# A change to a kernel

A Trainium2 kernel in raw Bass. Each change is traced through the code before it is run; then its result is given, and at the end why.

## The inputs

The reference program's inputs, by name, type and shape:

~~~text
x: float32 [2, 1024, 256]
ctx_1024: float32 [2, 77, 256]
mask_BxS2_if1: int32 [2, 77]
L0_attn_qW: float32 [4, 64, 64]
L0_attn_qb: float32 [4, 64]
L0_attn_kW: float32 [4, 64, 64]
L0_attn_kb: float32 [4, 64]
L0_attn_vW: float32 [4, 64, 64]
L0_attn_vb: float32 [4, 64]
L0_attn_oW: float32 [4, 64, 64]
L0_attn_ob: float32 [4, 64]
L0_attn_J: float32 [256]
L0_xattn_W0: float32 [256, 256]
L0_xattn_W1: float32 [256, 256]
L0_ffn_w1: float32 [8, 256, 1024]
L0_ffn_b1: float32 [8, 1024]
L0_ffn_w2: float32 [8, 1024, 256]
L0_ffn_b2: float32 [8, 256]
L1_attn_A_param: float32 [256]
L1_attn_B_vec: float32 [256]
L1_attn_C_vec: float32 [256]
L1_attn_D_vec: float32 [256]
L1_attn_W_proj: float32 [256, 256]
L1_attn_b_proj: float32 [256]
L1_attn_gamma: float32 [256]
L1_attn_beta: float32 [256]
L1_xattn_Wq: float32 [256, 256]
L1_xattn_bq: float32 [256]
L1_xattn_Wk: float32 [256, 256]
L1_xattn_bk: float32 [256]
L1_xattn_Wv: float32 [256, 256]
L1_xattn_bv: float32 [256]
L1_xattn_Wo: float32 [256, 256]
L1_xattn_bo: float32 [256]
L1_ffn_w_gate: float32 [768, 256]
L1_ffn_w_up: float32 [768, 256]
L1_ffn_w_down: float32 [256, 768]
~~~

## The kernel

This version passes the check below. Parts that the changes do not touch are left out, as marked.

~~~python
from contextlib import ExitStack
import concourse.bass as bass
import numpy as np
from concourse import mybir
F32 = mybir.dt.float32
F16 = mybir.dt.float16
I16 = mybir.dt.int16
U16 = mybir.dt.uint16
I32 = mybir.dt.int32
ACT = mybir.ActivationFunctionType
ALU = mybir.AluOpType
AX = mybir.AxisListType
MAXABS = bass.bass_isa.ReduceOp.absmax
P = 128
B, L, D = 2, 1024, 256
T = B * L // P
TB = T // B
KD = D // P
H, DH = 16, 16
NP = H // 2
UN = B * NP
NQ = 4
DQ = D // NQ
LC = 77
E, FF = 8, 1024
FT = FF // P
TE = T // E
I1, IC = 768, 768 // P
HC = H // KD
NC5 = -(-HC * LC // P)
BLK = 32
G4 = T // 4
LN_EPS = 1e-5
QUAT_EPS = 1e-6
QK_UP = 64.0
MAGIC = 12582912.0
QMAX = 32767.0
FMIN = float(np.finfo(np.float32).min)
NEGATIVE = {(1, 0), (2, 0), (3, 0), (2, 1), (3, 2), (1, 3)}
MEM_X, FFN_X, CONV_X, XA_X, QFF_X = range(0, 5 * G4, G4)
CONV_N = (CONV_X, CONV_X + 1, CONV_X + 2, CONV_X + 4)
XA_N = (CONV_X + 3, XA_X + 1, XA_X + 2, XA_X + 3)
# ... lines 43 to 48 stand in the diff
REST = H4 * LC - 2 * P
CHUNK = (0, P, 2 * P, 2 * P + 2 * REST, 3 * P + 2 * REST)
ROWS = (P, P, 2 * REST, P, P)
PAIRED = (0, 3, 1, 4, 2)
# ... lines 53 to 58 stand in the diff
SI_DVE = (0, 2, 4)
G2_AT = 17
X_TOP_AT = 3
UI_FIRST = (slice(0, 512), slice(512, T * P))
FINAL = ((0, 4), (4, 4), (8, 4), (12, 2), (14, 2))
def decoder(nc, a, out):
    w_kept = nc.dram_tensor("w_kept", (P, 18, D), F32, kind="Internal").ap()
    with ExitStack() as ctx:
        sems = {}
        def sem(name):
            if name not in sems:
                sems[name] = ctx.enter_context(nc.semaphore(name))
            return sems[name]
        WORDS = 53200
        arena = ctx.enter_context(nc.sbuf_tensor("arena", [P, WORDS], F32))
        PS = ctx.enter_context(nc.psum_tensor("banks", [P, 8, 512], F32))
        class Bump:
            def __init__(self, at, end):
                self.at, self.end = at, end
            def __call__(self, *shape, dt=F32):
                n = int(np.prod(shape))
                words = n if dt in (F32, I32) else (n + 1) // 2
# ... lines 81 to 91 left out
        X = keep(T, D)
        ident = keep(P)
# ... lines 94 to 105 left out
        xmax = keep(T)
# ... lines 107 to 115 left out
        Wq4 = low(KD, 4, D)
        bq4 = low(4, D)
        wraw = low(4, NQ, DQ)
        braw = low(4, NQ, DQ)
# ... lines 120 to 146 left out
        for _ in range(4):
# ... lines 148 to 151 left out
        QKH = att(2, UN, TB, 2, 2 * DH, dt=F16)
        VV = att(UN, TB, 2 * DH)
        QS = [att(TB, 2, 4, DH, dt=F16) for _ in range(2)]
        KS = [att(TB, 2, 4, DH, dt=F16) for _ in range(2)]
        QT = [att(L, dt=F16) for _ in range(2)]
        KT = [att(L, dt=F16) for _ in range(2)]
        PT = [att(2, 2, 512) for _ in range(2)]
        VS = [att(TB, 2, 32) for _ in range(2)]
        xTs = [att(KD, P) for _ in range(2)]
# ... lines 161 to 163 left out
        qk_sb = [prj(2, NQ, DQ) for _ in range(3)]
        sq = [prj(2 * D) for _ in range(2)]
        qn = [prj(2, NQ, DQ) for _ in range(2)]
        n2 = [prj(2, DQ) for _ in range(2)]
        nrm = [prj(2, DQ) for _ in range(2)]
        a5 = at(16384, 20480)
        ATT = [a5(2, D) for _ in range(2)]
        OT = [a5(2, KD, P) for _ in range(2)]
        rden = [a5(NP, 4) for _ in range(2)]
        mid = at(16384, 24576)
        hT = [mid(FT, TE * P) for _ in range(2)]
        b2b = mid(E, D)
        l1raw = [mid(KD, D) for _ in range(4)]
        XT = at(24576)(KD, T * P)
        zz = at(28672)
        ms = at(12288, 16384)
        memT = [[ms(512) for _ in range(G4)] for _ in range(2)]
        memE = [zz(4, LC) for _ in range(G4)]
        ctxR = zz(B, KD, HC, LC)
        memS = [zz(3, 4) for _ in range(4)]
# ... lines 184 to 202 left out
        qTx = [e0(KD, 512) for _ in range(2)]
# ... lines 204 to 211 left out
        Ex = [e2(HC, LC) for _ in range(3)] + [Ex3]
# ... lines 213 to 215 left out
        UF = f1(IC, T * P)
        GF = f1(IC, T * P)
        f2 = at(24576)
        ui = f2(IC, T * P, dt=I16)
        gi = f2(IC, T * P, dt=I16)
        si = [f2(T * P, dt=U16) for _ in range(2)]
        ones_row = l0x_late(P)
        spent = Bump(5000, 5000 + 2 * KD * I1)(T * P)
        f4 = at(24576 + IC * T * P)
        g_signed = [f4(IC, P, dt=I16) for _ in range(4)]
        u_signed = [f4(IC, P, dt=I16) for _ in range(4)]
# ... lines 227 to 230 left out
        def bank(n, dt=F32):
            v = PS[:, n, :]
            return v if dt == F32 else v.bitcast(dt)
# ... lines 234 to 236 left out
        def _(sp):
# ... lines 238 to 241 left out
            for g in range(G4):
                sp.dma_start(X[:, 4 * g:4 * g + 4, :], xf[:, 4 * g:4 * g + 4, :]).then_inc(sem(f"x_in{g}"), 16)
                if g == 0:
                    for m, b in enumerate(("qb", "kb", "vb", "ob")):
                        sp.dma_start(braw[:, m].rearrange("p w o -> p (w o)"),
                                     row(a["L0_attn_" + b].rearrange("w o -> (w o)")).to_broadcast([P, D])).then_inc(sem("quat_b_in"), 16)
# ... lines 248 to 255 left out
            sp.dma_start(keepm.bitcast(I32), a["mask_BxS2_if1"].rearrange("b l -> (b l)").rearrange("(a n) -> a n", a=1)
                         .to_broadcast([P, B * LC])).then_inc(sem("mem_in"), 16)
# ... lines 258 to 264 left out
            def turned(u):
# ... lines 266 to 268 left out
                if u >= 2:
                    sp.wait_ge(sem("qk_done"), 2 * TB * (u - 1))
                sp.dma_start(QT[u % 2].rearrange("p (k n) -> p k n", k=TB), QS[u % 2].rearrange("p k h s d -> p k (h s d)"),
# ... lines 272 to 275 left out
                sp.dma_start(KT[u % 2].rearrange("p (k n) -> p k n", k=TB), KS[u % 2].rearrange("p k h s d -> p k (h s d)"),
# ... lines 277 to 291 left out
            for i, w in enumerate(("L1_attn_b_proj", "L1_attn_gamma", "L1_attn_beta", "L1_xattn_bo")):
                sp.dma_start(bc1[:, i], row(a[w]).to_broadcast([P, D])).then_inc(sem("l1_w_in"), 16)
            sp.dma_start(bvb, row(a["L1_xattn_bv"]).to_broadcast([P, D])).then_inc(sem("l1_w_in"), 16)
            sp.dma_start(b2b.rearrange("p e d -> p (e d)"), row(a["L0_ffn_b2"].rearrange("e d -> (e d)")).to_broadcast([P, E * D])).then_inc(sem("ffn_b_in"), 16)
# ... lines 296 to 314 left out
        def _(pool):
            pool.memset(ident, 0.0).then_inc(sem("const"), 1)
            pool.memset(ctxv.rearrange("p b d -> p (b d)"), 0.0).then_inc(sem("ctx_zeroed"), 1)
            pool.wait_ge(sem("const"), 1)
            pool.affine_select(out=ident, in_=ident, compare_op=ALU.not_equal, fill=1.0, base=0,
                               pattern=[[-1, P]], channel_multiplier=1).then_inc(sem("const"), 1)
            pool.wait_ge(sem("const"), 2)
            pool.tensor_copy(ident16, ident).then_inc(sem("const"), 1)
            pool.memset(ones, 1.0).then_inc(sem("const"), 1)
            pool.memset(qeps, QUAT_EPS / QK_UP ** 2).then_inc(sem("const"), 1)
            pool.memset(expo, -0.5).then_inc(sem("const"), 1)
            pool.memset(minus_magic, -MAGIC).then_inc(sem("magic"), 1)
            pool.memset(Gm.rearrange("p b l -> p (b l)"), 0.0).then_inc(sem("const"), 1)
            for w in range(2):
                pool.memset(VS[w].rearrange("p t h w -> p (t h w)"), 0.0).then_inc(sem("const"), 1)
            def ln_power(step, n, at=0):
                pool.wait_ge(sem("ln_stat"), step + 1)
                pool.tensor_scalar(veps[:, at:at + n], mv[:, at:at + n, 1], LN_EPS, None, ALU.add).then_inc(sem("ln_eps"), 1)
                pool.wait_ge(sem("ln_eps"), step + 1)
                pool.tensor_tensor(rstd[:, at:at + n], veps[:, at:at + n], expo[:, at:at + n], ALU.pow).then_inc(sem("ln_rstd"), 1)
            def low_part(t):
                pool.wait_ge(sem("qn"), t + 1)
                pool.wait_ge(sem("qk_hi"), t + 1)
                u0 = NP * (t // TB)
                src = qn[t % 2].rearrange("p m c d -> p m (c d)").rearrange("p m (u w) -> p m u w", u=NP)
                for m in range(2):
                    hi, lo = (QKH[:, m, u0:u0 + NP, t % TB, part, :] for part in range(2))
# ... lines 342 to 348 stand in the diff
                pool.wait_ge(sem("n2_half"), t + 1)
                if t >= 2:
                    pool.wait_ge(sem("nrm"), t - 1)
# ... lines 352 to 357 stand in the diff
                                         bq4[:, 3:4, :].to_broadcast([P, 4, D]), ALU.add)
                ins.then_inc(sem("x_plus_bo"), 1)
            for q in range(8):
                ln_power(LN_A + q, 2, 2 * (q % 2))
            for hop in range(2):
                for g in range(G4):
                    pool.memset(memT[hop][g], 0.0).then_inc(sem("memT_zeroed"), 1)
            for g in range(G4):
                ln_power(LN_B + g, 4, 4 * (g % 2))
            pool.memset(hmask, 1.0).then_inc(sem("l1_mask"), 1)
            pool.wait_ge(sem("l1_mask"), 1)
            pool.affine_select(out=hmask, in_=hmask, compare_op=ALU.is_ge, fill=0.0, base=0,
                               pattern=[[-DH, HC]], channel_multiplier=1).then_inc(sem("l1_mask"), 1)
            pool.wait_ge(sem("l1_mask"), 2)
            pool.affine_select(out=hmask, in_=hmask, compare_op=ALU.is_ge, fill=0.0, base=DH - 1,
                               pattern=[[DH, HC]], channel_multiplier=-1).then_inc(sem("l1_mask"), 1)
            pool.memset(vmask, 1.0).then_inc(sem("l1_mask"), 1)
            pool.wait_ge(sem("l1_mask"), 4)
            for n, (i0, i1) in enumerate(((0, 3), (3, NC5))):
                pool.affine_select(out=vmask[:, i0:i1], in_=vmask[:, i0:i1], compare_op=ALU.is_ge, fill=0.0, base=CHUNK[i0],
                                   pattern=[[P, i1 - i0], [-LC, HC]], channel_multiplier=1).then_inc(sem("l1_mask"), 1)
# ... lines 379 to 382 left out
            for e in range(E):
                pool.wait_ge(sem("xg_tr"), FFN_X + e // 2 + 1)
                pool.tensor_tensor(X[:, 2 * e:2 * e + 2, :], X[:, 2 * e:2 * e + 2, :],
                                   b2b[:, e:e + 1, :].to_broadcast([P, 2, D]), ALU.add).then_inc(sem("x_plus_b2"), 1)
            def x_plus_bproj(g):
                pool.wait_ge(sem("ln_c"), 2 * g + 2 if g < 2 else E)
                pool.tensor_tensor(XB3[g], X[:, 4 * g:4 * g + 4, :], bc1[:, 0:1, :].to_broadcast([P, 4, D]), ALU.add).then_inc(sem("x3_plus"), 1)
            def x_plus_beta(g):
                pool.tensor_tensor(XG[g], X[:, 4 * g:4 * g + 4, :], bc1[:, 2:3, :].to_broadcast([P, 4, D]), ALU.add).then_inc(sem("x3_plus"), 1)
# ... lines 392 to 402 left out
            def x_plus_bo(g):
                pool.wait_ge(sem("xg_tr"), XA_N[g] + 1)
                pool.tensor_tensor(X[:, 4 * g:4 * g + 4, :], X[:, 4 * g:4 * g + 4, :],
                                   bc1[:, 3:4, :].to_broadcast([P, 4, D]), ALU.add).then_inc(sem("x_plus_box"), 1)
            def weights(n):
                pool.wait_ge(sem("xa_rs"), n + 1)
                pool.tensor_tensor(Ex[n % 4], Ex[n % 4], rdx[:, n % 4, :, None].to_broadcast([P, HC, LC]), ALU.mult).then_inc(sem("xa_w"), 1)
# ... lines 410 to 435 left out
        def _(act):
            act.dma_start(Jb, row(a["L0_attn_J"]).to_broadcast([P, D])).then_inc(sem("j_in"), 16)
# ... lines 438 to 442 left out
            for c in (1, 3):
                for o in range(NQ):
                    ins = act.activation(Wq4[64:128, c // 2, :, DQ * o:DQ * o + DQ], wraw[64:128, :, c ^ o, :], ACT.Copy, scale=sgn(c, o))
            ins.then_inc(sem("quat_w_upper"), 1)
            def x_evac(t):
                act.wait_ge(sem("x_tr"), t + 1)
                if t >= 2:
                    act.wait_ge(sem("v_mm"), t - 1)
                act.activation(xTs[t % 2], bank(t % 2)[:, 0:KD * P].rearrange("p (k n) -> p k n", k=KD), ACT.Copy).then_inc(sem("xT"), 1)
            def v_evac(t):
                act.wait_ge(sem("v_mm"), t + 1)
                act.activation(VV[:, NP * (t // TB):NP * (t // TB) + NP, t % TB, :],
                               bank(3 + 2 * (t % 2))[:, 0:D].rearrange("p (u w) -> p u w", u=NP), ACT.Copy).then_inc(sem("v_evac"), 1)
            def square(t):
                act.wait_ge(sem("qk_biased"), t + 1)
                if t >= 2:
                    act.wait_ge(sem("n2"), t - 1)
                act.activation(sq[t % 2], qk_sb[t % 3].rearrange("p m c d -> p (m c d)"), ACT.Square).then_inc(sem("sq"), 1)
            def norm(t):
                act.wait_ge(sem("n2"), t + 1)
                if t >= 2:
                    act.wait_ge(sem("qn"), t - 1)
                act.activation(nrm[t % 2].rearrange("p m d -> p (m d)"), n2[t % 2].rearrange("p m d -> p (m d)"), ACT.Sqrt,
                               scale=1.0 / QK_UP ** 2, bias=qeps).then_inc(sem("nrm"), 1)
            def high(t):
                act.wait_ge(sem("qn"), t + 1)
                u0 = NP * (t // TB)
                act.activation(QKH[:, :, u0:u0 + NP, t % TB, 0, :],
# ... lines 471 to 485 stand in the diff
                    n = 2 * (TB * u + kt) + half
                    act.wait_ge(sem("qk_done"), n + 1)
                    if half == 0 and TB * u + kt >= 2:
                        act.wait_ge(sem("pv_done"), TB * u + kt - 1)
                    act.activation(PT[kt % 2][:, half], PS[:, 2 * (n % 3):2 * (n % 3) + 2, :], ACT.Exp,
                                   scale=DH ** -0.5 / QK_UP ** 2).then_inc(sem("exp_done"), 1)
            act.activation(jred, jred, ACT.Exp)
            for u in range(UN):
                for kt in range(TB):
                    exps(u, kt)
            for q in range(8):
                act.wait_ge(sem("at_tr"), q + 1)
                if q >= 2:
                    act.wait_ge(sem("wo_mm"), q - 1)
                act.activation(OT[q % 2].rearrange("p h k n -> p (h k n)"), bank(4 + q % 2), ACT.Copy).then_inc(sem("oT"), 1)
            def xT_evac(n, g, b0=0):
                act.wait_ge(sem("xg_tr"), n + 1)
                act.activation(XT[:, :, 512 * g:512 * g + 512], PS[:, b0:b0 + 2, :], ACT.Copy).then_inc(sem("xgT"), 1)
            def l1_weight(n):
                act.wait_ge(sem("l1_wtr"), n + 1)
# ... lines 506 to 638 left out
            for c in range(IC):
                if c == 0:
                    act.wait_ge(sem("f_u_scale"), 1)
                for part in UI_FIRST if c == 0 else (slice(0, T * P),):
                    act.activation(ui[:, c, part], UF[:, c, part], ACT.Abs, scale=sc[:, 26:27]).then_inc(sem("f_ui"), 1)
# ... lines 644 to 656 left out
            for t in range(T):
# ... lines 658 to 660 left out
                if t + 4 < T:
                    f_signed(t + 4)
        @block.vector
        def _(dve):
            chain = [0]
            def link(ins):
                chain[0] += 1
                ins.then_inc(sem("dve_chain"), 1)
                dve.wait_ge(sem("dve_chain"), chain[0])
            dve.wait_ge(sem("j_in"), 16)
            link(dve.tensor_scalar(Jk, Jb, float(1 / (2 * np.pi)), MAGIC, ALU.mult, ALU.add))
            link(dve.tensor_scalar(Jk, Jk, MAGIC, None, ALU.subtract))
            link(dve.scalar_tensor_tensor(Jb, Jk, -6.28125, Jb, ALU.mult, ALU.add))
            link(dve.scalar_tensor_tensor(Jb, Jk, -float(2 * np.pi - 6.28125), Jb, ALU.mult, ALU.add))
            dve.tensor_scalar(Jb, Jb, 3.1415925, -3.1415925, ALU.min, ALU.max).then_inc(sem("j_red"), 1)
            dve.wait_ge(sem("quat_w_in"), 16 * 8)
            for c in (0, 2):
                for o in range(NQ):
                    ins = dve.tensor_scalar(Wq4[0:64, c // 2, :, DQ * o:DQ * o + DQ], wraw[0:64, :, c ^ o, :], sgn(c, o), None, ALU.mult)
            ins.then_inc(sem("quat_w"), 1)
            dve.wait_ge(sem("quat_b_in"), 16 * 4)
            for n, c in enumerate((1, 2, 3)):
                for o in range(NQ):
                    dst = bq4[:, :, DQ * o:DQ * o + DQ]
                    ins = dve.scalar_tensor_tensor(dst, braw[:, :, c ^ o, :], sgn(c, o), dst if n else braw[:, :, o, :], ALU.mult, ALU.add)
# ... lines 686 to 689 left out
            def mask():
                dve.wait_ge(sem("mem_in"), 16 * 5)
                link(dve.tensor_scalar(maskb.rearrange("p b l -> p (b l)"), keepm.bitcast(I32), 0.0, FMIN, ALU.is_equal, ALU.mult))
                dve.tensor_scalar(keepm, maskb.rearrange("p b l -> p (b l)"), 0.0, None, ALU.is_equal).then_inc(sem("mem_mask"), 1)
            def biased(t):
                dve.wait_ge(sem("qk_mm"), t + 1)
                if t >= 3:
                    dve.wait_ge(sem("sq"), t - 2)
                    dve.wait_ge(sem("qn"), t - 2)
                dve.tensor_tensor(qk_sb[t % 3].rearrange("p m c d -> p (m c d)"), bank(2 + 2 * (t % 2)), bq4[:, 0:2].rearrange("p m d -> p (m d)"),
                                  ALU.add).then_inc(sem("qk_biased"), 1)
            def normed(t):
                dve.wait_ge(sem("nrm"), t + 1)
                if t >= 2:
                    dve.wait_ge(sem("qk_lo"), t - 1)
                link(dve.reciprocal(nrm[t % 2], nrm[t % 2]))
                dve.wait_ge(sem("qk_biased"), t + 1)
                dve.tensor_tensor(qn[t % 2], qk_sb[t % 3], nrm[t % 2][:, :, None, :].to_broadcast([P, 2, NQ, DQ]), ALU.mult).then_inc(sem("qn"), 1)
            def low_part(t):
                dve.wait_ge(sem("qn"), t + 1)
                u0 = NP * (t // TB)
                src = qn[t % 2].rearrange("p m c d -> p m (c d)").rearrange("p m (u w) -> p m u w", u=NP)
                hi, lo = (QKH[:, :, u0:u0 + NP, t % TB, part, :] for part in range(2))
                link(dve.tensor_copy(hi, src))
# ... lines 714 to 719 stand in the diff
                    dve.wait_ge(sem("v_evac"), TB)
                    dve.wait_ge(sem("qk_lo"), TB)
                    dve.tensor_scalar(bq4[:, 2], bq4[:, 2], ec, None, ALU.mult)
                    for v in range(2):
                        ins = dve.tensor_scalar(VS[v][:, :, :, DH:DH + 1], ones[:, 0:1, None, None].to_broadcast([P, TB, 2, 1]), ec, None, ALU.mult)
                    link(ins)
                if u >= 2:
                    dve.wait_ge(sem("q_turned"), 16 * (u - 1))
                for s in range(4):
                    ins = dve.tensor_copy(QS[w][:, :, :, s, :], QKH[:, 0, u, :, s // 2, :].rearrange("p t (h d) -> p t h d", h=2))
                ins.then_inc(sem("qs"), 1)
                if u >= 2:
                    dve.wait_ge(sem("k_turned"), 16 * (u - 1))
                for s in range(4):
                    ins = dve.tensor_copy(KS[w][:, :, :, s, :], QKH[:, 1, u, :, s % 2, :].rearrange("p t (h d) -> p t h d", h=2))
                ins.then_inc(sem("ks"), 1)
                if u >= 2:
                    dve.wait_ge(sem("pv_done"), TB * (u - 1))
                for h in range(2):
                    bias = bq4[:, 2, 2 * DH * (u % NP) + DH * h:2 * DH * (u % NP) + DH * h + DH]
                    ins = dve.scalar_tensor_tensor(VS[w][:, :, h, 0:DH], VV[:, u, :, DH * h:DH * h + DH], ec,
                                                   bias[:, None, :].to_broadcast([P, TB, DH]), ALU.mult, ALU.add)
                ins.then_inc(sem("vs"), 1)
            def quantised(n, part):
                s6 = slice(6 * n, 6 * n + 6)
                w = wq[:, s6].rearrange("p k (j i) -> p (k j) i", i=BLK)
                wi = wint[:, s6].rearrange("p k (j i) -> p (k j) i", i=BLK)
                s, r = (v[:, s6].rearrange("p k j -> p (k j)") for v in (wsc, wrc))
                if part == 0:
                    dve.wait_ge(sem(("w_gate_raw", "w_up_raw", "w_down_raw")[n]), 16)
                    link(dve.tensor_reduce(s, w, AX.X, ALU.max, apply_absolute_value=True))
                    link(dve.tensor_scalar(s, s, float(np.float32(1) / np.float32(7)), 1e-12, ALU.mult, ALU.max))
                elif part == 1:
                    link(dve.reciprocal(r, s))
# ... lines 754 to 768 stand in the diff
                    dve.wait_ge(sem("mem_ctx_tr"), 1)
                    dve.tensor_copy(ctxT, bank(6)[:, 0:KD * B * LC].rearrange("p (k l) -> p k l", k=KD)).then_inc(sem("mem_ctxT"), 1)
                    dve.wait_ge(sem("vec_tr"), 1)
                    dve.tensor_copy(vecT, bank(7)[:, 0:E * FT + 6 * KD]).then_inc(sem("vec_T"), 1)
                if t == 6:
                    dve.wait_ge(sem("mem_mask"), 1)
                    for k in range(KD):
                        dve.wait_ge(sem("mem_cw_mm"), k + 1)
                        dve.tensor_tensor(CWT[:, k], bank(6 + k)[:, 0:2 * B * LC].rearrange("p (i l) -> p i l", i=2),
                                          keepm[:, None, :].to_broadcast([P, 2, B * LC]), ALU.mult).then_inc(sem("mem_cw"), 1)
# ... lines 779 to 792 stand in the diff
                view, n = tiles
                for j in range(n):
                    ins = dve.bn_stats(bstat[:, at + j, :], view(j))
                link(ins)
                for j in range(n):
                    ins = dve.bn_aggr(mv[:, at + j, :], bstat[:, at + j, :])
                return ins
            def normalise(src, dst, n, at=0):
                for j in range(n):
                    ins = dve.tensor_scalar(dst(j), src(j), mv[:, at + j, 0:1], rstd[:, at + j:at + j + 1], ALU.subtract, ALU.mult)
                return ins
            def pair(q):
                t = TB * (q // 4) + q % 4
                return lambda j: X[:, t + 4 * j, :]
            for q in range(8 + 3):
                if q < 8:
                    dve.wait_ge(sem("o_tr"), q + 1)
                    if q >= 2:
                        dve.wait_ge(sem("at_tr"), q - 1)
                    o = PS[:, 2 * (q % 2):2 * (q % 2) + 2, :].rearrange("p a b -> p (a b)").rearrange("p (u j w) -> p u j w", u=NP, j=4)
                    link(dve.reciprocal(rden[q % 2], o[:, :, :, DH]))
                    for half in range(2):
                        ins = dve.tensor_tensor(ATT[q % 2][:, half].rearrange("p (u h d) -> p u h d", u=NP, h=2),
                                                o[:, :, half::2, 0:DH], rden[q % 2][:, :, half::2, None].to_broadcast([P, NP, 2, DH]), ALU.mult)
                    ins.then_inc(sem("att"), 1)
                if 2 <= q < 8 + 2:
                    r = q - 2
                    t = TB * (r // 4) + r % 4
# ... lines 821 to 823 left out
                    link(dve.tensor_tensor(xv, bank(6 + r % 2).rearrange("p (h d) -> p h d", h=2), xv, ALU.add))
# ... lines 825 to 829 left out
            def mem_scores(hop, g):
# ... lines 831 to 834 left out
                link(dve.tensor_tensor(e, bank(2 + g).rearrange("p (j l) -> p j l", j=4)[:, :, 0:LC],
                                       maskb[:, g // 2:g // 2 + 1, :].to_broadcast([P, 4, LC]), ALU.add))
                link(dve.tensor_reduce(m[:, 0], e, AX.X, ALU.max))
                dve.tensor_tensor(e, e, m[:, 0, :, None].to_broadcast([P, 4, LC]), ALU.subtract).then_inc(sem("mem_d"), 1)
            def mem_weights(hop, g):
                dve.wait_ge(sem("mem_e"), G4 * hop + g + 1)
                e, m = memE[g], memS[g]
                link(dve.tensor_reduce(m[:, 1], e, AX.X, ALU.add))
                link(dve.reciprocal(m[:, 2], m[:, 1]))
                dve.tensor_tensor(e, e, m[:, 2, :, None].to_broadcast([P, 4, LC]), ALU.mult).then_inc(sem("mem_w"), 1)
            def mem_residual(g):
# ... lines 846 to 848 left out
                dve.scalar_tensor_tensor(xv.rearrange("p t d -> p (t d)"), xv.rearrange("p t d -> p (t d)"), 2.0,
                                         PS[:, b0:b0 + 2, :].rearrange("p a b -> p (a b)"), ALU.mult, ALU.add).then_inc(sem("mem_y"), 1)
# ... lines 851 to 862 left out
            for b in range(B):
                dve.tensor_copy(ctxR[:, b], ctxT[:, :, None, LC * b:LC * b + LC].to_broadcast([P, KD, HC, LC])).then_inc(sem("ctx_rep"), 1)
# ... lines 865 to 870 left out
            for c in range(KD):
                dve.wait_ge(sem("l1_k_mm"), 1)
                link(dve.tensor_scalar(kTx, bank(6)[:, D * c:D * c + B * LC], bkT[:, c:c + 1], -DH ** -0.5, ALU.add, ALU.mult))
# ... lines 874 to 877 left out
            for n, i in enumerate((4, 0, 1, 2, 3)):
                rows = ROWS[i]
                dve.wait_ge(sem("l1_v_mm"), n + 1)
                for b in range(B):
                    link(dve.tensor_tensor(vtmp.rearrange("p k d -> p (k d)")[0:rows, 0:D], bank(V_BANK[i])[0:rows, D * b:D * b + D], bvb[0:rows], ALU.add))
                    for k in range(KD):
                        ins = dve.tensor_tensor(Vx[0:rows, b, k, i].rearrange("p (h d) -> p h d", h=HC),
                                                vtmp.rearrange("p k d -> p (k d)")[0:rows, P * k:P * k + P].rearrange("p (h d) -> p h d", h=HC),
                                                vmask[0:rows, i, :, None].to_broadcast([rows, HC, DH]), ALU.mult)
# ... lines 887 to 889 left out
            for k in range(KD):
                dve.memset(Apow[:, k, 0:1], 1.0)
                ins = dve.tensor_tensor_scan(Apow[:, k, 1:L], sc[:, 20 + k:21 + k].to_broadcast([P, L - 1]),
                                             ones.to_broadcast([P, L - 1]), 1.0, ALU.mult, ALU.mult)
# ... lines 894 to 897 left out
            def convolved(n, part):
# ... lines 899 to 901 left out
                if part == 0:
# ... lines 903 to 906 left out
                    link(dve.tensor_tensor_scan(r, ones.to_broadcast([P, L]), z, 0.0, ALU.mult, ALU.add))
                else:
                    link(dve.tensor_tensor(z, r, CBrev[:, k, :], ALU.mult))
                    dve.scalar_tensor_tensor(r, xt, convD[:, k:k + 1], z, ALU.mult, ALU.add).then_inc(sem("conv"), 1)
            dve.sem_inc(sem("ffn_y_free"), 2)
            def expert_stats(e, at=0):
# ... lines 913 to 915 left out
                dve.tensor_tensor(xv, bank(4 + e % 2).rearrange("p (t d) -> p t d", t=2), xv, ALU.add).then_inc(sem("ffn_y_free"), 1)
# ... lines 917 to 932 left out
            def conv_out(g):
# ... lines 934 to 937 left out
                dve.tensor_tensor(xb.rearrange("p t d -> p (t d)"), PS[:, b0:b0 + 2, :].rearrange("p a b -> p (a b)"),
                                  xb.rearrange("p t d -> p (t d)"), ALU.add).then_inc(sem("proj_y"), 1)
# ... lines 940 to 942 left out
            def conv_affine(g, part):
                if part == 0:
# ... lines 945 to 947 left out
                for j in range(4):
                    xb = XB3[g][:, j, :]
                    if part == 0:
                        ins = dve.scalar_tensor_tensor(xb, xb, mv[:, j, 0:1], bc1[:, 1, :], ALU.subtract, ALU.mult)
                    else:
                        ins = dve.scalar_tensor_tensor(X[:, 4 * g + j, :], xb, rstd[:, j:j + 1], XG[g][:, j, :], ALU.mult, ALU.add)
# ... lines 954 to 976 left out
            def denom(n):
                dve.wait_ge(sem("xa_e"), n + 1)
                sums = mxs[:, 32 + 8 * (n % 4):40 + 8 * (n % 4)]
                link(dve.tensor_reduce(sums, Ex[n % 4], AX.X, ALU.add))
                dve.reciprocal(rdx[:, n % 4, :], sums).then_inc(sem("xa_rs"), 1)
            def residual(g, half):
# ... lines 983 to 986 left out
                dve.tensor_tensor(xv, bank(6 + half), xv, ALU.add).then_inc(sem("xa_y"), 1)
# ... lines 988 to 1031 left out
            def scale(src, dst, factor):
                link(dve.tensor_scalar(sc[:, dst:dst + 1], sc[:, src:src + 1], factor, None, ALU.mult))
                link(dve.tensor_scalar(sc[:, dst:dst + 1], sc[:, dst:dst + 1], float(np.float32(1) / np.float32(QMAX)), 1e-12, ALU.mult, ALU.max))
                link(dve.reciprocal(sc[:, dst + 2:dst + 3], sc[:, dst:dst + 1]))
            def magnitude(dst, src):
                return dve.tensor_reduce(dst, src, AX.X, ALU.max, apply_absolute_value=True)
# ... lines 1038 to 1044 left out
            for g in range(G4):
                dve.wait_ge(sem("xgT"), QFF_X + g + 1)
                for k in ((slice(0, 1), slice(1, 2)) if g == 0 else (slice(0, KD),)):
                    xt = XT[:, k, 512 * g:512 * g + 512]
                    link(dve.tensor_scalar(xt, xt, sc[:, 22:23], MAGIC, ALU.mult, ALU.add))
                    dve.tensor_scalar(xt, xt, MAGIC, None, ALU.subtract).then_inc(sem("xq"), 1)
# ... lines 1051 to 1098 left out
            for c in range(IC):
                for n, part in enumerate(UI_FIRST if c == 0 else (slice(0, T * P),)):
                    q = c + 1 if c else n
                    dve.wait_ge(sem("f_ui"), q + 1)
                    ins = dve.tensor_tensor_reduce(spent[:, part], gi[:, c, part], ui[:, c, part], 1.0, 0.0, ALU.mult, ALU.max, accum_out=xmax[:, 8 + q:9 + q])
# ... lines 1104 to 1115 left out
            def f_round(t):
                o = UF[:, :, P * t:P * t + P]
                dve.wait_ge(sem("f_o"), t + 1)
                dve.tensor_scalar(o, o, sc[:, 34:35], MAGIC, ALU.mult, ALU.add).then_inc(sem("f_round"), 1)
                if t + 2 < T:
# ... lines 1121 to 1123 left out
            for i, (t, n) in enumerate(FINAL):
# ... lines 1125 to 1127 left out
                dve.scalar_tensor_tensor(xv, PS[:, t % 8 // 2:(t % 8 + n) // 2, :].rearrange("p a b -> p (a b)"), sc[:, 33:34], xv,
                                         ALU.mult, ALU.add).then_inc(sem("down_y"), 1)
                dve.wait_ge(sem("down_y"), i + 1)
                stats((view, n)).then_inc(sem("ln_stat"), 1)
                for q in range(t + 8, min(t + 12, T)):
# ... lines 1133 to 1136 left out
        def _(pe):
            pe.wait_ge(sem("const"), 9)
            def x_turn(t):
                pe.wait_ge(sem(f"x_in{t // 4}"), 16)
                if t >= 2:
                    pe.wait_ge(sem("xT"), t - 1)
                for k in range(KD):
                    mm = pe.transpose(bank(t % 2)[:, P * k:P * k + P], X[:, t, P * k:P * k + P], ident)
                mm.then_inc(sem("x_tr"), 1)
            def project(t):
                pe.wait_ge(sem("xT"), t + 1)
                if t >= 2:
                    pe.wait_ge(sem("qk_biased"), t - 1)
                    pe.wait_ge(sem("v_evac"), t - 1)
                pb = 2 + 2 * (t % 2)
                for k in range(KD):
                    mm = pe.matmul(bank(pb), xTs[t % 2][:, k], Wq4[:, k, 0:2, :].rearrange("p m d -> p (m d)"), start=(k == 0), stop=(k == KD - 1))
                mm.then_inc(sem("qk_mm"), 1)
                for k in range(KD):
                    mm = pe.matmul(bank(pb + 1)[:, 0:D], xTs[t % 2][:, k], Wq4[:, k, 2, :], start=(k == 0), stop=(k == KD - 1))
                mm.then_inc(sem("v_mm"), 1)
            def scores(n):
                u, kt, half = n // (2 * TB), n // 2 % TB, n % 2
                if n % (2 * TB) == 0:
                    pe.wait_ge(sem("q_turned"), 16 * u + 16)
                    pe.wait_ge(sem("k_turned"), 16 * u + 16)
                if n >= 3:
                    pe.wait_ge(sem("exp_done"), n - 2)
                for h in range(2):
                    mm = pe.matmul(bank(2 * (n % 3) + h), KT[u % 2][64 * h:64 * h + 64, P * kt:P * kt + P],
                                   QT[u % 2][64 * h:64 * h + 64, 512 * half:512 * half + 512], start=True, stop=True)
                mm.then_inc(sem("qk_done"), 1)
            def values(u, kt):
                w = u % 2
                pe.wait_ge(sem("exp_done"), 2 * (TB * u + kt) + 2)
                if kt == 0:
                    pe.wait_ge(sem("vs"), u + 1)
                    if u >= 1:
                        pe.wait_ge(sem("o_evac"), u)
                for h in range(2):
                    for half in range(2):
                        j = 2 * h + half
# ... lines 1179 to 1195 stand in the diff
                    pe.wait_ge(sem("mem_in"), 16 * 5)
                    for k in range(KD):
                        for b in range(B):
                            mm = pe.transpose(bank(6)[:, B * LC * k + LC * b:B * LC * k + LC * b + LC], ctxv[0:LC, b, P * k:P * k + P], ident[0:LC, 0:LC])
                    mm.then_inc(sem("mem_ctx_tr"), 1)
                    pe.wait_ge(sem("vec_in"), 16 * 7)
                    nv = E * FT + 6 * KD
                    pe.transpose(bank(7)[:, 0:nv], vraw[0:nv, :], ident[0:nv, 0:nv]).then_inc(sem("vec_tr"), 1)
                if t == 5:
                    pe.wait_ge(sem("mem_ctxT"), 1)
                    pe.wait_ge(sem("vec_T"), 1)
                    for k in range(KD):
                        for hop in range(2):
                            for m in range(KD):
                                mm = pe.matmul(bank(6 + k)[:, B * LC * hop:B * LC * hop + B * LC], Wmem[:, hop, m, P * k:P * k + P], ctxT[:, m, :],
                                               start=(m == 0), stop=(m == KD - 1))
                        mm.then_inc(sem("mem_cw_mm"), 1)
                if t == 7:
                    pe.wait_ge(sem("mem_cw"), KD)
                    for b in range(B):
                        for k in range(KD):
# ... lines 1217 to 1224 stand in the diff
                attn_unit(u)
            def out_turn(q):
                b, i = q // 4, q % 4
                if q == 0:
                    pe.wait_ge(sem("o_evac"), UN)
                if q >= 2:
                    pe.wait_ge(sem("att"), q - 1)
                for n in range(NP):
                    mm = pe.transpose(PS[:, 2 * (q % 2) + n // 4, P * (n % 4):P * (n % 4) + P], OSB[:, NP * b + n, P * i:P * i + P], ident)
                mm.then_inc(sem("o_tr"), 1)
            def att_turn(q):
                pe.wait_ge(sem("att"), q + 1)
                if q >= 2:
                    pe.wait_ge(sem("oT"), q - 1)
                for n in range(4):
                    mm = pe.transpose(bank(4 + q % 2)[:, P * n:P * n + P], ATT[q % 2][:, n // 2, P * (n % 2):P * (n % 2) + P], ident)
                mm.then_inc(sem("at_tr"), 1)
            def out_proj(q):
                pe.wait_ge(sem("oT"), q + 1)
                if q >= 2:
                    pe.wait_ge(sem("ln_stat"), LN_A + q - 1)
                for half in range(2):
                    for k in range(KD):
                        mm = pe.matmul(bank(6 + q % 2)[:, D * half:D * half + D], OT[q % 2][:, half, k], Wq4[:, k, 3, :], start=(k == 0), stop=(k == KD - 1))
# ... lines 1249 to 1257 left out
            def x_group_turn(ready, n, turn, g, b0=0, lag=0):
# ... lines 1259 to 1261 left out
                for k in range(KD):
                    for j in range(4):
                        mm = pe.transpose(bank(b0 + k)[:, P * j:P * j + P], X[:, 4 * g + j, P * k:P * k + P], ident)
                mm.then_inc(sem("xg_tr"), 1)
            def l1_turn(n):
# ... lines 1267 to 1271 left out
                src = l1raw[n] if n < 4 else WoRaw
                for k in range(KD):
                    for m in range(KD):
                        mm = pe.transpose(bank(6 + n % 2)[:, D * k + P * m:D * k + P * m + P], src[:, m, P * k:P * k + P], ident)
# ... lines 1276 to 1291 left out
            def mem_turn(hop, g):
# ... lines 1293 to 1296 left out
                for j in range(4):
                    mm = pe.transpose(bank(g % 2)[0:LC, P * j:P * j + P], memE[g][:, j, :], ident)
# ... lines 1299 to 1410 left out
            def x_turn4(g):
# ... lines 1412 to 1418 left out
                for k in range(KD):
                    for j in range(4):
                        mm = pe.transpose(bank(6 + k)[:, P * j:P * j + P], X[:, 4 * g + j, P * k:P * k + P], ident)
# ... lines 1422 to 1442 left out
            def p_turn(n):
# ... lines 1444 to 1447 left out
                for c, i in enumerate(PAIRED):
                    mm = pe.transpose(PS[0:ROWS[i], 4 + c // 4, P * (c % 4):P * (c % 4) + P], e[:, CHUNK[i]:CHUNK[i] + ROWS[i]], ident)
# ... lines 1450 to 1480 left out
            def wq_turn(n):
# ... lines 1482 to 1487 left out
                for j in range(4):
                    i = 4 * (n % 3) + j
                    if w < 2:
                        k, c = i // IC, i % IC
                        src = wraw1[:, IC * w + c, P * k:P * k + P]
                    else:
                        c, k = i // KD, i % KD
                        src = wraw1[:, 12:18].rearrange("p (k c) d -> p k (c d)", k=KD)[:, k, P * c:P * c + P]
                    mm = pe.transpose(bank(n % 2)[:, P * j:P * j + P], src, ident)
# ... lines 1497 to 1542 left out
            def x_top():
                pe.wait_ge(sem("x_amax"), 1)
                pe.transpose(bank(2)[0:1, 0:P], sc[:, 0:1], ident).then_inc(sem("x_amax_row"), 1)
# ... lines 1546 to 1568 left out
            for t in range(T):
# ... lines 1570 to 1595 left out
~~~

## The check

Each version is built for the chip and then run in the instruction-level simulator with its race detector on. The run must end, and the outputs must be finite and agree with the reference within bounds. A version can fail by a data race, a semaphore race, a deadlock, NaN or inf, wrong values, a read of memory that it has not written, or a refusal by the build. The simulator fills memory that was never written with NaN and refuses most reads of bytes that still belong to an earlier tile.

## Change 1, to the kernel above

~~~diff
--- before.py
+++ after.py
@@ -43,6 +43,8 @@
 LN_A, LN_B, LN_C, LN_E, LN_F = 0, 8, 8 + G4, 8 + 3 * G4 + E, 9 + 4 * G4 + E
 LN_CN = tuple(range(LN_C, LN_C + E - 2)) + (LN_C + E, LN_C + E + 3)
 LN_DN = (LN_CN[6] - 2, LN_CN[6] - 1, LN_CN[7] - 2, LN_CN[7] - 1) + tuple(range(LN_CN[7] + 1, LN_E))
+HT = 10
+LATE = T - HT
 UX = T * KD
 AHEAD = 3
 H4 = HC // 2
@@ -53,6 +55,7 @@
 V_BANK = (4, 5, 6, 7, 7)
 VALUES_IN = {None: (6, slice(0, 512)), 0: (6, slice(0, 256)), 1: (2, slice(256, 512))}
 XA_LN = {5: (LN_DN[4],), 7: (LN_DN[5],), 9: (LN_DN[6],), 12: (LN_DN[7],), 17: (LN_E,), 23: (LN_E + 1,), 30: (LN_E + 2,)}
+RSQRT_SEED = 0x5F3759DF
 MATRICES = (1, 2, 0)
 WQ_AT = {UX - 2: (0, 1), UX - 1: (2,)}
 WQ_LAST = ((4, 5), (6, 7), (8,), ())
@@ -342,7 +345,7 @@
                     ins = pool.tensor_tensor(lo, src[:, m], hi, ALU.subtract)
                 ins.then_inc(sem("qk_lo"), 1)
             pool.wait_ge(sem("quat_b"), 1)
-            for t in range(T):
+            for t in range(HT):
                 pool.wait_ge(sem("sq"), t + 1)
                 s4 = sq[t % 2].rearrange("p (m c d) -> p m c d", m=2, c=NQ)
                 pool.tensor_tensor(s4[:, :, 0:2], s4[:, :, 0:2], s4[:, :, 2:4], ALU.add).then_inc(sem("n2_half"), 1)
@@ -352,6 +355,34 @@
                 pool.tensor_tensor(n2[t % 2], s4[:, :, 0], s4[:, :, 1], ALU.add).then_inc(sem("n2"), 1)
                 if t >= 3:
                     low_part(t - 3)
+            def late_norm(i):
+                t = HT + i
+                pool.wait_ge(sem("qk_biased"), t + 1)
+                if i == 0:
+                    pool.wait_ge(sem("qn"), HT)
+                qk = qk_sb[t % 3].rearrange("p m c d -> p (m c d)")
+                pool.tensor_tensor(sq[t % 2], qk, qk, ALU.mult).then_inc(sem("sq"), 1)
+                pool.wait_ge(sem("sq"), t + 1)
+                s4 = sq[t % 2].rearrange("p (m c d) -> p m c d", m=2, c=NQ)
+                pool.tensor_tensor(s4[:, :, 0:2], s4[:, :, 0:2], s4[:, :, 2:4], ALU.add).then_inc(sem("n2_half"), 1)
+                pool.wait_ge(sem("n2_half"), t + 1)
+                if i >= 2:
+                    pool.wait_ge(sem("qn"), t - 1)
+                pool.tensor_tensor(n2[t % 2], s4[:, :, 0], s4[:, :, 1], ALU.add).then_inc(sem("n2"), 1)
+            def late_low(i):
+                t = HT + i
+                pool.wait_ge(sem("qn"), t + 1)
+                u0 = NP * (t // TB)
+                src = qn[t % 2].rearrange("p m c d -> p m (c d)").rearrange("p m (u w) -> p m u w", u=NP)
+                for m in range(2):
+                    hi, lo = (QKH[:, m, u0:u0 + NP, t % TB, part, :] for part in range(2))
+                    ins = pool.tensor_tensor(lo, src[:, m], hi, ALU.subtract)
+                ins.then_inc(sem("qk_lo"), 1)
+            for i in range(LATE + 1):
+                if i < LATE:
+                    late_norm(i)
+                if i >= 1:
+                    late_low(i - 1)
             pool.wait_ge(sem("x_tr"), T)
             for g in range(G4):
                 ins = pool.tensor_tensor(X[:, 4 * g:4 * g + 4, :], X[:, 4 * g:4 * g + 4, :],
@@ -471,15 +502,15 @@
                                qn[t % 2].rearrange("p m c d -> p m (c d)").rearrange("p m (u w) -> p m u w", u=NP), ACT.Copy).then_inc(sem("qk_hi"), 1)
             act.wait_ge(sem("const"), 9)
             x_evac(0)
-            for t in range(T + 1):
-                if t + 1 < T:
+            for t in range(HT + 1):
+                if t + 1 < HT:
                     x_evac(t + 1)
-                if 3 <= t < T:
+                if 3 <= t < HT:
                     high(t - 3)
-                if t < T:
+                if t < HT:
                     square(t)
                     v_evac(t)
-                if 1 <= t <= T:
+                if t >= 1:
                     norm(t - 1)
             def exps(u, kt):
                 for half in range(2):
@@ -714,6 +745,9 @@
                 dve.tensor_tensor(lo, src, hi, ALU.subtract).then_inc(sem("qk_lo"), 1)
             def stage(u):
                 w = u % 2
+                if u == NP:
+                    dve.wait_ge(sem("v_evac"), T)
+                    dve.wait_ge(sem("qk_lo"), T)
                 if u == 0:
                     dve.wait_ge(sem("j_exp"), 1)
                     dve.wait_ge(sem("const"), 9)
@@ -754,15 +788,54 @@
                     link(dve.tensor_tensor(wi, w, r[:, :, None].to_broadcast([P, 48, BLK]), ALU.mult))
                 else:
                     dve.tensor_tensor(w, wi, s[:, :, None].to_broadcast([P, 48, BLK]), ALU.mult).then_inc(sem("w_deq"), 1)
+            def late_x(i):
+                t = HT + i
+                dve.wait_ge(sem("x_tr"), t + 1)
+                dve.tensor_copy(xTs[t % 2], bank(7)[:, 0:D].rearrange("p (k n) -> p k n", k=KD)).then_inc(sem("xT"), 1)
+            def late_biased(i):
+                t = HT + i
+                dve.wait_ge(sem("qk_mm"), t + 1)
+                dve.tensor_tensor(qk_sb[t % 3].rearrange("p m c d -> p (m c d)"), bank(7), bq4[:, 0:2].rearrange("p m d -> p (m d)"),
+                                  ALU.add).then_inc(sem("qk_biased"), 1)
+            def late_qn(i):
+                t = HT + i
+                y, v = nrm[t % 2].rearrange("p m d -> p (m d)"), n2[t % 2].rearrange("p m d -> p (m d)")
+                w = sq[t % 2][:, 0:2 * DQ]
+                dve.wait_ge(sem("n2"), t + 1)
+                if i >= 2:
+                    dve.wait_ge(sem("qk_lo"), t - 1)
+                link(dve.tensor_scalar(v, v, 1.0 / QK_UP ** 2, QUAT_EPS / QK_UP ** 2, ALU.mult, ALU.add))
+                link(dve.tensor_scalar(y.bitcast(I32), v.bitcast(I32), -0.5, float(RSQRT_SEED), ALU.mult, ALU.add))
+                for _ in range(3):
+                    link(dve.scalar_tensor_tensor(w, y, -0.5, y, ALU.mult, ALU.mult))
+                    link(dve.tensor_tensor(w, w, v, ALU.mult))
+                    link(dve.scalar_tensor_tensor(y, w, 1.5, y, ALU.add, ALU.mult))
+                link(dve.tensor_tensor(qn[t % 2], qk_sb[t % 3], nrm[t % 2][:, :, None, :].to_broadcast([P, 2, NQ, DQ]), ALU.mult))
+                u0 = NP * (t // TB)
+                dve.tensor_copy(QKH[:, :, u0:u0 + NP, t % TB, 0, :],
+                                qn[t % 2].rearrange("p m c d -> p m (c d)").rearrange("p m (u w) -> p m u w", u=NP)).then_inc(sem("qn"), 1)
+            def late_v(i):
+                t = HT + i
+                dve.wait_ge(sem("v_mm"), t + 1)
+                dve.tensor_copy(VV[:, NP * (t // TB):NP * (t // TB) + NP, t % TB, :],
+                                bank(7)[:, 0:D].rearrange("p (u w) -> p u w", u=NP)).then_inc(sem("v_evac"), 1)
             def attn_unit(u):
                 if u + 1 < UN:
                     stage(u + 1)
                 if 1 <= u <= 9:
                     quantised((u - 1) // 3, (u - 1) % 3)
+                if u < LATE:
+                    late_biased(u)
+                if 1 <= u <= LATE:
+                    late_qn(u - 1)
+                if u < LATE:
+                    late_v(u)
+                if u + 1 < LATE:
+                    late_x(u + 1)
                 dve.wait_ge(sem("pv_done"), TB * u + TB)
                 dve.tensor_copy(OSB[:, u], bank(6)).then_inc(sem("o_evac"), 1)
-            for t in range(T + 3):
-                if t < T:
+            for t in range(HT + 3):
+                if t < HT:
                     biased(t)
                 if t == 4:
                     mask()
@@ -779,14 +852,13 @@
                 if t == 8:
                     dve.wait_ge(sem("mem_g_mm"), 1)
                     dve.tensor_copy(Gm[0:LC], bank(6)[0:LC, 0:B * LC].rearrange("p (b l) -> p b l", b=B)).then_inc(sem("mem_g"), 1)
-                if 2 <= t < T + 2:
+                if 2 <= t < HT + 2:
                     normed(t - 2)
-                if t >= T:
+                if t >= HT:
                     low_part(t - 3)
-                if t == TB + 3:
+                if t == TB + 2:
                     stage(0)
-            dve.wait_ge(sem("v_evac"), T)
-            dve.wait_ge(sem("qk_lo"), T)
+            late_x(0)
             for u in range(UN):
                 attn_unit(u)
             def stats(tiles, at=0):
@@ -1179,17 +1251,47 @@
                         mm = pe.matmul(PS[32 * j:32 * j + 32, 6, :], VS[w][:, kt, h, :], PT[kt % 2][:, half, h, :],
                                        start=(kt == 0), stop=(kt == TB - 1))
                 mm.then_inc(sem("pv_done"), 1)
+            def late_turn(i):
+                t = HT + i
+                if t % 4 == 0 or i == 0:
+                    pe.wait_ge(sem(f"x_in{t // 4}"), 16)
+                if i >= 1:
+                    pe.wait_ge(sem("v_evac"), t)
+                for k in range(KD):
+                    mm = pe.transpose(bank(7)[:, P * k:P * k + P], X[:, t, P * k:P * k + P], ident)
+                mm.then_inc(sem("x_tr"), 1)
+            def late_project(i, kt):
+                t = HT + i
+                x = xTs[t % 2]
+                if kt == 0:
+                    pe.wait_ge(sem("xT"), t + 1)
+                if kt < 4:
+                    m, k = kt // 2, kt % 2
+                    mm = pe.matmul(bank(7)[:, D * m:D * m + D], x[:, k], Wq4[:, k, m, :], start=(k == 0), stop=(k == KD - 1))
+                    if kt == 3:
+                        mm.then_inc(sem("qk_mm"), 1)
+                if kt in (4, 5):
+                    k = kt - 4
+                    if k == 0:
+                        pe.wait_ge(sem("qk_biased"), t + 1)
+                    mm = pe.matmul(bank(7)[:, 0:D], x[:, k], Wq4[:, k, 2, :], start=(k == 0), stop=(k == KD - 1))
+                    if k == KD - 1:
+                        mm.then_inc(sem("v_mm"), 1)
             def attn_unit(u):
                 for kt in range(TB):
                     for n in range(2 * (TB * u + kt) + 3, 2 * (TB * u + kt) + 5):
                         if n < 2 * TB * UN:
                             scores(n)
+                    if kt == TB - 1 and u + 1 < LATE:
+                        late_turn(u + 1)
                     values(u, kt)
+                    if u < LATE:
+                        late_project(u, kt)
             x_turn(0)
             pe.wait_ge(sem("quat_w"), 1)
             pe.wait_ge(sem("quat_w_upper"), 1)
-            for t in range(T):
-                if t + 1 < T:
+            for t in range(HT):
+                if t + 1 < HT:
                     x_turn(t + 1)
                 project(t)
                 if t == 3:
@@ -1217,8 +1319,9 @@
                             mm = pe.matmul(bank(6)[0:LC, LC * b:LC * b + LC], ctxT[:, k, LC * b:LC * b + LC], CWT[:, k, 1, LC * b:LC * b + LC],
                                            start=(k == 0), stop=(k == KD - 1))
                     mm.then_inc(sem("mem_g_mm"), 1)
-            pe.wait_ge(sem("qk_biased"), T)
-            pe.wait_ge(sem("v_evac"), T)
+            late_turn(0)
+            pe.wait_ge(sem("qk_biased"), HT)
+            pe.wait_ge(sem("v_evac"), HT)
             for n in range(3):
                 scores(n)
             for u in range(UN):
~~~

### Trace

1. The hunks in order.
 - Constants: HT = 10, LATE = 6, RSQRT_SEED.
 - Pool: the early loop shrinks to tiles 0..9. `late_norm` and `late_low` are added for tiles 10..15, touching `sq`, `n2`, `qn`, `QKH` and the semaphores sq, n2_half, n2, qk_lo.
 - ACT: the projection loop ends at tile 9, so `high` covers only 0..6.
 - DVE: `stage(8)` gains waits on v_evac and qk_lo. `late_x`, `late_biased` and `late_v` on bank 7, and `late_qn`, enter `attn_unit`. The loop ends at HT+3, `stage(0)` moves to t = 10, and the two waits for T after the loop go.
 - PE: `late_turn` and `late_project` on bank 7 are added, the project loop shrinks, and the waits before scores drop to HT.

2. Early loops: who makes the low parts of tiles 0..9? Pool runs `low_part(t - 3)` for t = 3..9, tiles 0..6. DVE runs it at t = 10, 11, 12, tiles 7, 8, 9. ACT `high` covers 0..6, matching Pool's qk_hi waits up to 7. DVE tiles write their own hi part. Each tile has one producer.

3. Does qk_lo mix Pool and DVE increments unsafely? `normed(8)` waits qk_lo >= 7, Pool's seven, before DVE issues `low_part(7)`. At t = 10 that makes 8, and `stage(0)` follows in the same iteration with `wait_ge(sem("qk_lo"), TB)`. `normed(9)` waits for 8. Pool's next increment needs qn >= 11, which only `late_qn(0)` gives. `late_qn(2)` waits for 11 = 7 + 3 + `late_low(0)`. No count is reachable by the wrong set.

4. Other semaphores change incrementer.
 - xT: ACT gives 10. PE waits for all ten in `project(9)` before `late_turn(0)` raises x_tr to 11, which `late_x(0)` awaits.
 - v_evac: PE waits for 10 before the scores, and `late_v(0)` needs v_mm 11, issued later.
 - sq: Pool's first late increment follows `wait_ge(sem("qn"), HT)`, which follows nrm 10, n2 10 and so sq 10.
 All three handovers are ordered.

5. Bank 7 before the late phase: `vec_tr` wrote it at t = 3 and PE waited vec_T at t = 5. The mem_cw matmul used it at t = 5, and PE waited mem_cw KD at t = 7. Thus `late_turn(0)` after tile 9 finds it free. Scores use banks 0..5 and values bank 6. Banks 0 and 1 were evacuated by xT 10, and banks 2..5 by qk_biased 10 and v_evac 10.

6. Bank 7 inside unit 0, t = 10. Transposes fill columns 0:256; `late_x(0)` copies and raises xT to 11. At kt 0 PE waits for 11, then kt 0..3 write columns 0:256 and 256:512. The m = 1 `start` clears the written bits of the whole bank, as the Trainium skill's PSUM page states, but the m = 0 group has already ended, and its data stays. `late_biased(0)` reads after qk_mm 11. At kt 4 PE waits qk_biased 11, then writes v; `late_v(0)` reads after v_mm 11. At kt 7 `late_turn(1)` waits v_evac 11. The last trip, `late_project(5)`, ends at v_mm 16, and no `late_turn(6)` exists because `u + 1 < LATE` fails. Every change of owner has a wait, so no collision.

7. Can the four queues lock? DVE in unit u runs `stage(u+1)`, `late_biased(u)`, `late_qn(u-1)`, `late_v(u)`, `late_x(u+1)`, then pv_done. Unit 2: `late_biased(2)` needs PE kt 3. `late_qn(1)` needs n2 12 from `late_norm(1)`, which needed qk_biased 12 from unit 1. `late_v(2)` needs kt 5. `late_x(3)` needs PE kt 7, whose `late_turn(3)` needs v_evac 13 from `late_v(2)`. Unit 3: `late_qn(2)` needs qk_lo 11 and n2 13; Pool runs `late_low(0)` after `late_norm(1)`, then `late_norm(2)` on qk_biased 13 and qn 11. In unit 6 `late_qn(5)` raises qn to 16, `late_low(5)` raises qk_lo to 16, and in unit 7 `stage(8)` meets its waits. PE's need for q_turned of unit u+1 comes at kt 6, after `stage(u+1)` opened DVE's unit. No cycle.

8. `late_norm` writes `sq[t % 2]` before its wait on qn, yet `late_qn` uses `w = sq[t % 2][:, 0:2 * DQ]` as scratch. Does `late_norm(2)` overwrite `sq[0]` under `late_qn(0)`? It first waits qk_biased 13, raised by `late_biased(2)` in unit 2. `late_qn(0)` ran in unit 1 and every use of w is followed by a `link` wait. `late_norm(3)` against `late_qn(1)`: units 3 and 2, likewise. In the other direction, DVE touches w only after n2 t+1, when Pool has finished reading. This closes.

9. Remaining buffers.
 - `n2`: `late_norm(2)` waits qn 11, so `late_qn(0)` is done; tiles 8 and 9 were read by ACT before qn 10.
 - `qk_sb`: `late_biased(0)` reuses tile 7's slot, whose square preceded nrm 8. `late_biased(3)` reuses tile 10's, already read by Pool (n2 11) and DVE.
 - `qn`: `late_qn(0)` and `(1)` follow tiles 8 and 9, read only by DVE; later ones wait qk_lo t-1.
 - `xTs[0]`: tile 8's matmuls precede `late_turn(0)`, and the skill's TensorE page states matmuls complete in order.
 - `X`: Pool adds bo only after x_tr 16.

10. Arithmetic. `v` becomes n2/4096 + 1e-6/4096, the argument ACT's Sqrt took. `y` as int32 is -0.5·bits + 0x5F3759DF. The VectorE page says integers go through fp32, exact only below 2^24; the error of about a hundred units in the seed is negligible. Newton: w = -0.5y², w·v, y(w + 1.5); three trips reach about fp32 accuracy. The dependent steps all carry `link`.

11. Does `stage(u)` for u < 8 read late data? It indexes `QKH[:, 0, u]` and `VV[:, u]`, batch 0, tiles 0..7, complete at `stage(0)`. Late tiles write only units 8..15, and `stage(8)` waits for v_evac and qk_lo 16 before reading them, which replaces the removed waits.

12. `prj` now stays live while `OSB` is written. The origins of both are in left-out lines. The visible `prj` list needs 1536 + 1024 + 1024 + 256 + 256 = 4096 words; overlap with `OSB` cannot be settled from the print, and no printed line shows one.

13. Weighing: no printed line yields a race, a lock or a bad value. The riskiest new access is the `sq` scratch shared by DVE and Pool, closed by the `late_biased(u)` increment that follows the linked `late_qn` of the unit before. The residual doubt is the unseen placement of `prj`. The forecast is a pass.

Verdict before the run: it passes the check (chance of passing: 82 in 100).

### Result

The version passed the check. It also gave the right result on a Trainium2 chip.

## Why change 1 passed

A near version failed with a data race:

~~~text
PsumBankConflict: PSUM bank conflict (core 0): DVE READ(banks) and the earlier PE WRITE(banks) both use PSUM bank 7, partitions 0-31, and nothing orders them: the earlier instruction is PE instruction #149 and engine DVE is only synchronized with PE instructions through #147.
Prior Instruction I-4741 :  PE Matmult out=[dt.float32@banks_set+3968:[[4096, 128], [1, 128]]] in=[dt.float32@arena_set+4096:[[53200, 128], [1, 128]], dt.float32@arena_set+2944:[[53200, 128], [1, 128]]] start_tensor_calc=True stop_tensor_calc=True is_transpose=True tile_size=(128, 128) tile_position=(0, 0)  update:S[x_tr]++1
[cut]
~~~

From that version to this one:

~~~diff
--- before.py
+++ after.py
@@ -792,5 +792,5 @@
                 t = HT + i
                 dve.wait_ge(sem("x_tr"), t + 1)
-                dve.tensor_copy(xTs[t % 2], bank(7)[:, 256:512].rearrange("p (k n) -> p k n", k=KD)).then_inc(sem("xT"), 1)
+                dve.tensor_copy(xTs[t % 2], bank(7)[:, 0:D].rearrange("p (k n) -> p k n", k=KD)).then_inc(sem("xT"), 1)
             def late_biased(i):
                 t = HT + i
@@ -1257,7 +1257,7 @@
                     pe.wait_ge(sem(f"x_in{t // 4}"), 16)
                 if i >= 1:
-                    pe.wait_ge(sem("qk_biased"), t)
+                    pe.wait_ge(sem("v_evac"), t)
                 for k in range(KD):
-                    mm = pe.transpose(bank(7)[:, D + P * k:D + P * k + P], X[:, t, P * k:P * k + P], ident)
+                    mm = pe.transpose(bank(7)[:, P * k:P * k + P], X[:, t, P * k:P * k + P], ident)
                 mm.then_inc(sem("x_tr"), 1)
             def late_project(i, kt):
@@ -1266,6 +1266,4 @@
                 if kt == 0:
                     pe.wait_ge(sem("xT"), t + 1)
-                    if i >= 1:
-                        pe.wait_ge(sem("v_evac"), t)
                 if kt < 4:
                     m, k = kt // 2, kt % 2
@@ -1273,6 +1271,6 @@
                     if kt == 3:
                         mm.then_inc(sem("qk_mm"), 1)
-                if kt in (5, 6):
-                    k = kt - 5
+                if kt in (4, 5):
+                    k = kt - 4
                     if k == 0:
                         pe.wait_ge(sem("qk_biased"), t + 1)
@@ -1280,6 +1278,4 @@
                     if k == KD - 1:
                         mm.then_inc(sem("v_mm"), 1)
-                if kt == 6 and i + 1 < LATE:
-                    late_turn(i + 1)
             def attn_unit(u):
                 for kt in range(TB):
@@ -1287,4 +1283,6 @@
                         if n < 2 * TB * UN:
                             scores(n)
+                    if kt == TB - 1 and u + 1 < LATE:
+                        late_turn(u + 1)
                     values(u, kt)
                     if u < LATE:
~~~

The likeliest break was bank 7, which serves in turn for the transposed tile, the q/k projection and the v projection of each late tile. PE must not write the next tile's transposes there while DVE still runs `late_v`. In this version `late_turn(u + 1)` is issued at `kt == TB - 1` and first meets `pe.wait_ge(sem("v_evac"), t)`: for tile 11 it waits for 11, the count that `late_v(0)` raises on finishing its read.

The near version issued the turn right after the v matmuls and waited there only for `qk_biased`, which was already met, and took `v_evac` later, before the projection. Its transposes wrote columns 256:512 while v lay in columns 0:256. The printed offset is 3968 = 7 × 512 + 384, the second transpose of a tile, which carries `x_tr`. DVE was synchronized only through #147, likely the matmul raising `v_mm`, so the reader is likely `late_v`.

The rule is by bank and quadrant, not by address: the message says so, and the Trainium skill's PSUM page says disjoint columns still collide. Moving the columns alone would not have helped; the wait is what counts. The near version on a chip: not run.

The trace in hindsight. Step 6 decided it: it follows bank 7 through tile 10 and closes the reuse with "At kt 7 `late_turn(1)` waits v_evac 11", the very wait the near version had placed too late. 

Step 13 ranks the `sq` scratch as riskiest, while the near run failed in bank 7; the closure given for `sq` still agrees with the code. Step 12 rested on left-out lines: the place of `prj` beside `OSB`. Its 4096 words recount correctly (1536 + 1024 + 1024 + 256 + 256). The simulator pass settles that doubt for the checker, and the separate chip run gave the right result.

To carry over. When one PSUM bank is reused in turn by several PE and DVE steps, check that each new PE write waits for the last DVE read of that bank, even when the columns are disjoint.
